# A change to a kernel

A Trainium2 kernel in raw Bass for eight cores. Each change is traced through the code before it is run; then its result is given, and at the end why.

## The inputs

From the reference program:

~~~python
kernel_name = 'mk_macaron_d1_jaxref_1024_153f2c'
def setup_inputs(seed: int = 0):
    np.random.seed(seed)
    _w = jnp.asarray
    def _L0_attn_setup():
        import jax, jax.numpy as jnp
        import numpy as np
        B, S, D = (4, 4096, 1024)
        C = 8.0
        key = jax.random.key(seed)
        k_x, k_wa, k_wx, k_ba, k_bx, k_lam = jax.random.split(key, 6)
        x = jax.random.normal(k_x, (B, S, D), dtype=jnp.float32)
        std = 1.0 / np.sqrt(D)
        Wa = jax.random.normal(k_wa, (D, D), dtype=jnp.float32) * std
        Wx = jax.random.normal(k_wx, (D, D), dtype=jnp.float32) * std
        ba = jax.random.normal(k_ba, (D,), dtype=jnp.float32) * 0.02
        bx = jax.random.normal(k_bx, (D,), dtype=jnp.float32) * 0.02
        u = jax.random.uniform(k_lam, (D,), dtype=jnp.float32, minval=0.9, maxval=0.999)
        Lam = -jnp.log(jnp.power(u, -1.0 / C) - 1.0)
        return {'x': x, 'Wa': Wa, 'Wx': Wx, 'ba': ba, 'bx': bx, 'Lam': Lam}
    _L0_attn_in = _L0_attn_setup()
    def _L0_ffn_setup():
        import jax, jax.numpy as jnp
        import numpy as np
        EPS = 1e-05
        def rmsnorm(x):
            return x * jax.lax.rsqrt(jnp.mean(x * x, axis=-1, keepdims=True) + EPS)
        def act_quant(x):
            scale = 127.0 / jnp.clip(jnp.max(jnp.abs(x), axis=-1, keepdims=True), 1e-05)
            q = jnp.clip(jnp.round(x * scale), -128.0, 127.0) / scale
            return x + jax.lax.stop_gradient(q - x)
        def weight_quant(w):
            scale = 1.0 / jnp.clip(jnp.mean(jnp.abs(w)), 1e-05)
            q = jnp.clip(jnp.round(w * scale), -1.0, 1.0) / scale
            return w + jax.lax.stop_gradient(q - w)
        def bitlinear(x, w, b):
            xq = act_quant(rmsnorm(x))
            wq = weight_quant(w)
            return jnp.einsum('bsd,fd->bsf', xq, wq) + b
        key = jax.random.key(seed)
        k0, k1, k2 = jax.random.split(key, 3)
        B, S, D, F = (2, 8192, 1024, 4096)
        x = jax.random.normal(k0, (B, S, D), dtype=jnp.float32)
        w1 = jax.random.normal(k1, (F, D), dtype=jnp.float32) * (1.0 / np.sqrt(D))
        b1 = jnp.zeros((F,), dtype=jnp.float32)
        w2 = jax.random.normal(k2, (D, F), dtype=jnp.float32) * (1.0 / np.sqrt(F))
        b2 = jnp.zeros((D,), dtype=jnp.float32)
        return {'x': x, 'w1': w1, 'b1': b1, 'w2': w2, 'b2': b2}
    _L0_ffn_in = _L0_ffn_setup()
    _d = {
        "L0_attn_x": _L0_attn_in["x"],
        "L0_attn_Wa": _L0_attn_in["Wa"],
        "L0_attn_Wx": _L0_attn_in["Wx"],
        "L0_attn_ba": _L0_attn_in["ba"],
        "L0_attn_bx": _L0_attn_in["bx"],
        "L0_attn_Lam": _L0_attn_in["Lam"],
        "L0_ffn_w1": _L0_ffn_in["w1"],
        "L0_ffn_b1": _L0_ffn_in["b1"],
        "L0_ffn_w2": _L0_ffn_in["w2"],
        "L0_ffn_b2": _L0_ffn_in["b2"],
    }
    _x0 = _d["L0_attn_x"]
    _d["L0_attn_x"] = jax.random.normal(jax.random.fold_in(jax.random.key(seed), 1), (16, 4096, 1024), dtype=_x0.dtype)
    del _x0
    return _d
~~~

## The kernel

This version passes the check below. Parts that the changes do not touch are left out, as marked.

~~~python
import numpy as np
import ml_dtypes
from contextlib import ExitStack
import concourse.bass as bass
import concourse.mybir as mybir
from concourse.bass_utils import run_bass_kernel_spmd
F32 = mybir.dt.float32
BF16 = mybir.dt.bfloat16
F16 = mybir.dt.float16
F8 = mybir.dt.float8e4
I8 = mybir.dt.int8
AF = mybir.ActivationFunctionType
ALU = mybir.AluOpType
AX = mybir.AxisListType
D = 1024
F = 4096
NCORES = 8
EPS = 1e-5
C_GRIF = 8.0
ENGINES = ("sync", "tensor", "vector", "scalar", "gpsimd")
class Sched:
    DONE = {"tensor": "sT", "vector": "sV", "scalar": "sS", "gpsimd": "sG"}
    def __init__(self, nc, semnames):
        self.nc = nc
        self.sems = {}
        self.count = {n: 0 for n in semnames}
        self.semnames = semnames
        self.q = {e: [] for e in ENGINES}
        self.entry = {}
    def make_sems(self, stack):
        for n in self.semnames:
            self.sems[n] = stack.enter_context(self.nc.semaphore(n))
    def fence(self, toks):
        self.entry = {e: list(toks) for e in ENGINES}
    def queue(self, eng, fn, sem, n, waits):
        waits = [w for w in list(waits) + self.entry.pop(eng, []) if w is not None]
        for s, v in waits:
            if v > self.count[s]:
                raise AssertionError(f"wait on future {s}: {v} > {self.count[s]}")
        self.q[eng].append((tuple(waits), fn, sem, n))
        self.count[sem] += n
        return (sem, self.count[sem])
    def put(self, eng, fn, waits=()):
        return self.queue(eng, fn, self.DONE[eng], 1, waits)
    def dma(self, sem, dst, src, waits=()):
        return self.queue("sync", lambda q: q.dma_start(dst, src), sem, 16, waits)
    def tok(self, sem):
        return (sem, self.count[sem])
    def flush(self, block):
# ... lines 50 to 53 left out
            def body(engine, ops=ops):
                passed = {}
                for waits, fn, sem, n in ops:
                    for s, v in waits:
                        if passed.get(s, 0) >= v:
                            continue
                        engine.wait_ge(self.sems[s], v)
                        passed[s] = v
                    fn(engine).then_inc(self.sems[sem], n)
            getattr(block, eng)(body)
        self.q = {e: [] for e in ENGINES}
def build_program(B_core=2, S_seq=4096):
    NTOK = B_core * S_seq
    GPERSEQ = S_seq // 128
    nc = bass.Bass("TRN2", target_bir_lowering=False)
    x_in = nc.dram_tensor("L0_attn_x", [B_core, S_seq, D], F32, kind="ExternalInput").ap()
    wa_in = nc.dram_tensor("L0_attn_Wa", [D, D], F32, kind="ExternalInput").ap()
    wx_in = nc.dram_tensor("L0_attn_Wx", [D, D], F32, kind="ExternalInput").ap()
    ba_in = nc.dram_tensor("L0_attn_ba", [D], F32, kind="ExternalInput").ap()
    bx_in = nc.dram_tensor("L0_attn_bx", [D], F32, kind="ExternalInput").ap()
    lam_in = nc.dram_tensor("L0_attn_Lam", [D], F32, kind="ExternalInput").ap()
    w1_in = nc.dram_tensor("L0_ffn_w1", [F, D], F32, kind="ExternalInput").ap()
    b1_in = nc.dram_tensor("L0_ffn_b1", [F], F32, kind="ExternalInput").ap()
    w2_in = nc.dram_tensor("L0_ffn_w2", [D, F], F32, kind="ExternalInput").ap()
    b2_in = nc.dram_tensor("L0_ffn_b2", [D], F32, kind="ExternalInput").ap()
    id_f_in = nc.dram_tensor("ident_f32", [128, 128], F32, kind="ExternalInput").ap()
    nc.dram_tensor("ident_f16", [128, 128], F16, kind="ExternalInput")
    id_b_in = nc.dram_tensor("ident_bf16", [128, 128], BF16, kind="ExternalInput").ap()
    y_out = nc.dram_tensor("y", [B_core, S_seq, D], F32, kind="ExternalOutput").ap()
    xs1 = nc.dram_tensor("xs1", [B_core, S_seq, D], F32, kind="Internal").ap()
    xs2 = nc.dram_tensor("xs2", [B_core, S_seq, D], F32, kind="Internal").ap()
    wg = nc.dram_tensor("wg", [8, 128, 2 * D], BF16, kind="Internal").ap()
    sch = Sched(nc, ["sC", "sW", "sLA", "sLB", "sOA", "sOB", "sGL", "sGO", "sWA", "sWB", "sWC",
                     "sT", "sV", "sS", "sG"]
                + [f"sR{i}" for i in range(34)] + [f"sH{i}" for i in range(6)])
    put, dma = sch.put, sch.dma
    def gtile(g):
        return g // GPERSEQ, (g % GPERSEQ) * 128
    with ExitStack() as top:
        sch.make_sems(top)
        sb = lambda name, shape, dt=F32: top.enter_context(nc.sbuf_tensor(name, shape, dt))
        w1T = sb("w1T", [128, 8 * F], F8)
        w2T = sb("w2T", [128, 32 * D], F8)
        ident_f = sb("ident_f", [128, 128])
        ident_b = sb("ident_b", [128, 128], BF16)
        nhalf = sb("nhalf", [128, 1])
        coef_h = sb("coef_h", [128, 8])
        ba_h = sb("ba_h", [128, 8])
        bx_h = sb("bx_h", [128, 8])
        carry = sb("carry", [128, 8])
        wM1 = sb("wM1", [128, 1])
        wM2h = sb("wM2h", [128, 1])
        sw1 = sb("sw1", [128, 1])
        sw2 = sb("sw2", [128, 1])
        def weights(early):
            NB = 26
            with ExitStack() as ph:
                psb = lambda n, shape, dt=F32: ph.enter_context(
                    nc.sbuf_tensor("p0" + n, shape, dt))
                ring = [psb(f"_ring{i}", [128, 1024]) for i in range(NB)]
                junk = psb("_junk", [128, 1024], BF16)
                t8 = [psb(f"_t8{i}", [128, 1024], I8) for i in range(4)]
                ones = psb("_ones", [128, 128])
                sums = psb("_sums", [128, 64])
                tot = psb("_tot", [128, 4])
                vec8 = [psb(f"_vec{i}", [8, 128]) for i in range(3)]
                pq = [ph.enter_context(nc.psum_tensor(f"p0_q{i}", [128, 1024], BF16))
                      for i in range(4)]
                pc = ph.enter_context(nc.psum_tensor("p0_c", [128, 512], F32))
                buf = [r[:] for r in ring]
                buf += [w2T[:, i * 4096:(i + 1) * 4096].bitcast(F32) for i in range(8)]
                put("vector", lambda v: v.memset(nhalf[:], -0.5))
                t_ones = put("vector", lambda v: v.memset(ones[:], 1.0))
                slot_free = [None] * len(buf)
                slot_load = [None] * len(buf)
                issued = [0]
                st = {}
                def load_to(i, src):
                    slot_load[i] = dma(f"sR{i}", buf[i], src, [slot_free[i], slot_load[i]])
                    return i, slot_load[i]
                def fetch(src):
                    i = issued[0] % NB
                    issued[0] += 1
                    return load_to(i, src) + (issued[0],)
                def abs_sum(i, ld, n):
                    if n % 2 == 0:
                        t = put("scalar", lambda s: s.activation(
                            junk[:], buf[i], AF.Abs, accum_out=sums[:, n:n + 1]),
                            waits=[ld, st.get("junk")])
                        st["junk"] = t
                    else:
                        t = put("vector", lambda v: v.tensor_reduce(
                            sums[:, n:n + 1], buf[i], axis=AX.X, op=ALU.add,
                            apply_absolute_value=True), waits=[ld])
                    slot_free[i] = t
                    st["sum" + t[0]] = t
                def mean(n0, sw, wm, deq, c):
                    a = put("vector", lambda v: v.reduce_sum(
                        tot[:, c:c + 1], sums[:, n0:n0 + 32], axis=AX.X),
                        waits=[st["sumsS"], st["sumsV"]])
                    a = put("tensor", lambda t: t.matmul(
                        pc[:, c:c + 1], ones[:], tot[:, c:c + 1], start=True, stop=True),
                        waits=[a, t_ones])
                    a = put("vector", lambda v: v.tensor_scalar(
                        tot[:, c + 2:c + 3], pc[:, c:c + 1], 1.0 / (F * D), EPS,
                        op0=ALU.mult, op1=ALU.max), waits=[a])
                    st["pc"] = a
                    t_s = put("vector", lambda v: v.reciprocal(sw[:], tot[:, c + 2:c + 3]),
                              waits=[a])
                    put("vector", lambda v: v.tensor_single_scalar(
                        wm[:], tot[:, c + 2:c + 3], deq, op=ALU.mult), waits=[a])
                    return t_s
                def ternary(i, ld, sw, t_s, n, dst, on_vector):
                    b = n % 4
                    t_q = put("vector", lambda v: v.tensor_single_scalar(
                        t8[b][:], buf[i], sw[:], op=ALU.mult),
                        waits=[ld, t_s, st.get("tmm%d" % b)])
                    slot_free[i] = t_q
                    words = t8[b][:].bitcast(BF16)
                    for k in range(4):
                        t_m = put("tensor", lambda t, k=k: t.transpose(
                            pq[b][:, k * 128:(k + 1) * 128],
                            words[:, k * 128:(k + 1) * 128], ident_b[:]),
                            waits=[t_q, t_c, st.get("tev%d" % b)] if k == 0 else [])
                    st["tmm%d" % b] = t_m
                    src = pq[b][:, 0:512].bitcast(I8).rearrange("p (k c i) -> p k i c", k=4, i=2)
                    out = dst.rearrange("p (k i) c -> p k i c", i=2)
                    if on_vector:
                        t_e = put("vector", lambda v: v.tensor_scalar(
                            out, src, 1.0, -1.0, op0=ALU.min, op1=ALU.max,
                            saturate=False), waits=[t_m])
                    else:
                        t_e = put("scalar", lambda s: s.activation(
                            out, src, AF.Sign, saturate=False), waits=[t_m])
                    st["tev%d" % b] = t_e
                w1r = w1T[:].rearrange("p (k f) -> p k f", k=8)
                w2r = w2T[:].rearrange("p (k d) -> p k d", k=32)
                def rows1(c):
                    return w1_in[c * 128:(c + 1) * 128, :]
                def rows2(c):
                    d, f = c // 4 * 128, c % 4 * 1024
                    return w2_in[d:d + 128, f:f + 1024]
                def dst1(c):
                    return w1r[:, :, c * 128:(c + 1) * 128]
                def dst2(c):
                    db, fq = c // 4, c % 4
                    return w2r[:, fq * 8:(fq + 1) * 8, db * 128:(db + 1) * 128]
                held = {}
                for c in range(32):
                    held[c] = load_to(NB + c, rows1(c)) if c < 8 else fetch(rows1(c))[:2]
                    abs_sum(*held[c], c)
                dma("sC", ident_f[:], id_f_in)
                dma("sC", ident_b[:], id_b_in)
                for i, vin in enumerate((lam_in, ba_in, bx_in)):
                    dma("sC", vec8[i][:], vin.rearrange("(c p) -> c p", p=128))
                t_c = sch.tok("sC")
                t_s1 = mean(0, sw1, wM1, 1.0 / 127.0, 0)
                n = 0
                held2 = {}
                for c in list(range(8, 32)) + list(range(8)):
                    ternary(*held[c], sw1, t_s1, n, dst1(c), n % 8 == 7)
                    held2[n] = fetch(rows2(n))
                    abs_sum(*held2[n][:2], 32 + n)
                    n += 1
                for i, (dst, mul) in enumerate(((coef_h, 1.0), (ba_h, 0.5), (bx_h, 0.5))):
                    t_v = put("tensor", lambda t, i=i: t.transpose(
                        pc[:, 8 + i * 8:16 + i * 8], vec8[i][:], ident_f[0:8, 0:8]),
                        waits=[t_c, st["pc"]])
                    t_v = put("vector", lambda v, i=i, dst=dst, mul=mul:
                              v.tensor_single_scalar(dst[:], pc[:, 8 + i * 8:16 + i * 8],
                                                     mul, op=ALU.mult), waits=[t_v])
                    st["pc"] = t_v
                    if i == 0:
                        t_l = t_v
                t_l = put("scalar", lambda s: s.activation(
                    coef_h[:], coef_h[:], AF.Exp, scale=-1.0), waits=[t_l])
                t_l = put("scalar", lambda s: s.activation(
                    coef_h[:], coef_h[:], AF.Ln, bias=1.0), waits=[t_l])
                put("vector", lambda v: v.tensor_single_scalar(
                    coef_h[:], coef_h[:], -0.5 * C_GRIF, op=ALU.mult), waits=[t_l])
                early()
                t_s2 = mean(32, sw2, wM2h, 0.5 / 127.0, 1)
                late = [c for c in range(32) if issued[0] - held2[c][2] < NB]
                again = [c for c in range(32) if c not in late]
                for c in late:
                    ternary(*held2[c][:2], sw2, t_s2, n, dst2(c), n % 3 == 2)
                    n += 1
                    if again:
                        e = again.pop(0)
                        held2[e] = fetch(rows2(e))
                        late.append(e)
            return [sch.tok(s) for s in ("sT", "sV", "sS")]
        def plan():
            n_tiles = NTOK // 128
            n1 = n3 = 0
            slots = []
            while n3 < n_tiles:
                i = len(slots)
                due = n1 < n_tiles and 1 + 3 * (n1 // 2) - (n1 % 2 == 0) <= i
                if not due and n3 < n_tiles and i >= 5 + 3 * (n3 // 2) + 6 and n3 < n1:
                    slots.append((3, n3))
                    n3 += 1
                elif n1 < n_tiles:
                    slots.append((1, n1))
                    n1 += 1
                else:
                    slots.append(None)
            return slots
        def stream_phase():
            NX = 4
            NW = 3
            TW = 256
            NG = NTOK // TW
            PERSEQ = S_seq // TW
            slots = plan()
            tiles = [s for s in slots if s is not None]
            tile_at = {}
            for j, s in enumerate(slots):
                if s is not None:
                    tile_at[j] = len(tile_at)
            with ExitStack() as ph:
                psb = lambda n, shape, dt=F32: ph.enter_context(nc.sbuf_tensor(n, shape, dt))
                b2c = psb("f_b2c", [128, D])
                xb = [psb(f"f_xb{i}", [128, D]) for i in range(NX)]
                xc = psb("f_xc", [128, D])
                q1 = psb("f_q1", [128, D], I8)
                q1T = [psb(f"f_q1T{i}", [128, D], F16) for i in range(2)]
                bnb = psb("f_bnb", [128, 12])
                cols = [psb(f"f_col{i}", [128, 32]) for i in range(3)]
                aux = [ph.enter_context(nc.psum_tensor(f"aux{i}", [128, 512], F32))
                       for i in range(2)]
                with nc.Block("stream") as blk:
                    T = [dict() for _ in tiles]
                    G = [dict() for _ in range(NG)]
# ... lines 288 to 293 left out
                    def tile(j):
                        return tile_at.get(j)
                    def before(n, k):
                        return T[n - k] if n >= k else {}
                    def next_aux():
                        i = aux_n[0] % 2
                        aux_n[0] += 1
                        return i
                    def col(n, i, w=1):
                        return cols[n % 3][:, i:i + w]
                    MEAN, VAR, MX1, S1, VV, KK, C1, GM, MX2, S2, SQ, MS, RS, C2 = (
                        0, 1, 2, 3, 4, 5, 6, 8, 12, 13, 14, 16, 17, 18)
                    def load(n):
                        kind, m = tiles[n]
                        waits = [before(n, NX).get("stored"), before(n, 2).get("load")]
                        if kind == 3:
                            waits.append(G[m // 2]["stored"])
                        b, r = gtile(m)
                        T[n]["load"] = dma("sLA" if n % 2 == 0 else "sLB", xb[n % NX][:],
                                           (x_in if kind == 1 else xs2)[b, r:r + 128, :], waits)
                    def stats(n):
                        tj = T[n]
                        x = xb[n % NX]
                        prev3 = before(n, 3)
                        put("vector", lambda v: v.bn_stats(bnb[:, 0:6], x[:, 0:512]),
                            waits=[tj["load"], before(n, 1).get("mv")])
                        a = put("vector", lambda v: v.bn_stats(bnb[:, 6:12], x[:, 512:1024]))
                        mv = put("vector", lambda v: v.bn_aggr(col(n, MEAN, 2), bnb[:]),
                                 waits=[a, prev3.get("out"), prev3.get("c2"), prev3.get("q2")])
                        tj["mv"] = mv
                        tj["xc"] = put("vector", lambda v: v.tensor_single_scalar(
                            xc[:], x[:], col(n, MEAN), op=ALU.subtract),
                            waits=[mv, before(n, 1).get("q1")])
                        tj["xb2"] = put("gpsimd", lambda g: g.tensor_tensor(
                            x[:], x[:], b2c[:], op=ALU.add), waits=tok_b2 + [tj["xc"]])
                    def quant1(n):
                        tj = T[n]
                        mx = put("vector", lambda v: v.reduce_max(
                            col(n, MX1), xc[:], axis=AX.X, apply_absolute_value=True),
                            waits=[tj["xc"]])
                        a = put("vector", lambda v: v.tensor_scalar(
                            col(n, S1), col(n, MX1), 1e-10, 1.0 / 127.0,
                            op0=ALU.max, op1=ALU.mult), waits=[mx])
                        s1 = put("vector", lambda v: v.reciprocal(col(n, S1), col(n, S1)),
                                 waits=[a])
                        tj["q1"] = put("scalar", lambda s: s.activation(
                            q1[:], xc[:], AF.Copy, scale=col(n, S1)),
                            waits=[s1, before(n, 1).get("t1")])
                        a = put("gpsimd", lambda g: g.tensor_scalar(
                            col(n, VV), col(n, VAR), 1.0 + EPS, EPS * EPS,
                            op0=ALU.mult, op1=ALU.add), waits=[tj["mv"]])
                        a = put("gpsimd", lambda g: g.tensor_tensor(
                            col(n, KK), col(n, VV), nhalf[:], op=ALU.pow), waits=[a])
                        a = put("gpsimd", lambda g: g.tensor_scalar(
                            col(n, C1), col(n, MX1), col(n, KK), EPS,
                            op0=ALU.mult, op1=ALU.max), waits=[a, mx])
                        tj["c1"] = put("gpsimd", lambda g: g.tensor_tensor(
                            col(n, C1), col(n, C1), wM1[:], op=ALU.mult), waits=[a])
                    def transp(src, blocks, dst, waits_pe, waits_act):
                        i = next_aux()
                        words = src.bitcast(BF16)
                        out = aux[i][:].bitcast(BF16)
                        for c in range(blocks):
                            a = put("tensor", lambda t, c=c: t.transpose(
                                out[:, c * 128:(c + 1) * 128],
                                words[:, c * 128:(c + 1) * 128], ident_b[:]),
                                waits=(waits_pe + aux_free[i]) if c == 0 else [])
                        pair = out[:, 0:blocks * 128].bitcast(I8).rearrange(
                            "p (c t i) -> p c i t", t=128, i=2)
# ... lines 363 to 367 left out
                    def t1(n):
                        T[n]["t1"], T[n]["q1T"] = transp(
                            q1[:], 4, q1T[n % 2][:], [T[n]["q1"]], [before(n, 2).get("mm1")])
                    def mm1(n, p):
                        tj = T[n]
                        i = p % 2
# ... lines 374 to 382 left out
                        tj["mm1"] = a
                    def evict1(n, p):
                        tj = T[n]
                        prev = before(n, 1)
                        i = p % 2
                        sl = slice(p * 1024, (p + 1) * 1024)
                        ev = put("vector", lambda v: v.scalar_tensor_tensor(
                            hg[:, sl], pm[i][:], col(n, C1), b1c[:, sl],
                            op0=ALU.mult, op1=ALU.add),
                            waits=[tj["mm1"], tj["c1"], prev.get("q2"), prev.get("sq"), tok_b1])
                        pm_free[i] = ev
                        tj["gelu%d" % p] = put("scalar", lambda s: s.activation(
                            hg[:, sl], hg[:, sl], AF.Gelu), waits=[ev])
                    def gmax(n, p):
                        sl = slice(p * 1024, (p + 1) * 1024)
                        T[n]["gm"] = put("vector", lambda v: v.reduce_max(
                            col(n, GM + p), hg[:, sl], axis=AX.X, apply_absolute_value=True),
                            waits=[T[n]["gelu%d" % p]])
                    def square(n, hf):
                        tj = T[n]
                        sl = slice(hf * 2048, (hf + 1) * 2048)
                        tj["sq"] = put("scalar", lambda s: s.activation(
                            sqj[:], hg[:, sl], AF.Square, accum_out=col(n, SQ + hf)),
                            waits=[tj["gelu%d" % (2 * hf + 1)], tj.get("sq"),
                                   before(n, 1).get("sq")])
                    def scale2(n):
                        tj = T[n]
                        mx = put("vector", lambda v: v.reduce_max(
                            col(n, MX2), col(n, GM, 4), axis=AX.X), waits=[tj["gm"]])
                        a = put("vector", lambda v: v.tensor_scalar(
                            col(n, S2), col(n, MX2), 1e-5 * EPS ** 0.5, 1.0 / 127.0,
                            op0=ALU.max, op1=ALU.mult), waits=[mx])
                        tj["s2"] = put("vector", lambda v: v.reciprocal(
                            col(n, S2), col(n, S2)), waits=[a])
                        tj["mx2"] = mx
                    def quant2(n, p):
                        sl = slice(p * 1024, (p + 1) * 1024)
                        T[n]["q2"] = put("vector", lambda v: v.tensor_single_scalar(
                            q2[:, sl], hg[:, sl], col(n, S2), op=ALU.mult),
                            waits=[T[n]["s2"], before(n, 1).get("t2")])
                    def scale2b(n):
                        tj = T[n]
                        a = put("gpsimd", lambda g: g.tensor_tensor(
                            col(n, MS), col(n, SQ), col(n, SQ + 1), op=ALU.add),
                            waits=[tj["sq"]])
                        a = put("gpsimd", lambda g: g.tensor_scalar(
                            col(n, MS), col(n, MS), 1.0 / F, EPS, op0=ALU.mult, op1=ALU.add),
# ... lines 430 to 432 left out
                        a = put("gpsimd", lambda g: g.tensor_scalar(
                            col(n, C2), col(n, MX2), col(n, RS), EPS,
                            op0=ALU.mult, op1=ALU.max), waits=[a, tj["mx2"]])
                        tj["c2"] = put("gpsimd", lambda g: g.tensor_tensor(
                            col(n, C2), col(n, C2), wM2h[:], op=ALU.mult), waits=[a])
                    def t2(n, g):
                        T[n]["t2"], T[n]["q2T%d" % g] = transp(
                            q2[:, g * 2048:(g + 1) * 2048], 8,
                            q2T[:, g * 2048:(g + 1) * 2048],
                            [T[n]["q2"]], [before(n, 1).get("mm2")])
# ... lines 443 to 469 left out
                            done1[m] = tj["stored"]
                    gate_prep = {}
                    def g_before(t):
                        return G[t - 1] if t >= 1 else gate_prep
                    def gate_fetch(u):
                        src, c = (wa_in, wx_in)[u // 8], u % 8
                        gate_prep["load%d" % u] = dma(
                            "sH%d" % (u % 6), raw[u % 6], src[c * 128:(c + 1) * 128, :],
                            [gate_prep.get("load%d" % (u - 6)), gate_prep.get("cast%d" % (u - 6))])
                    def gate_piece(u):
                        i = next_aux()
                        h = u % 2
                        a = put("vector", lambda v: v.tensor_copy(half16[h], raw[u % 6]),
                                waits=[gate_prep["load%d" % u], gate_prep.get("tr%d" % (u - 2))])
                        gate_prep["cast%d" % u] = a
                        out = aux[i][:].bitcast(BF16)
                        for k in range(8):
                            b = put("tensor", lambda t, k=k: t.transpose(
                                out[:, k * 128:(k + 1) * 128],
                                half16[h][:, k * 128:(k + 1) * 128], ident_b[:]),
                                waits=[a] + aux_free[i] if k == 0 else [])
                        gate_prep["tr%d" % u] = b
                        e = put("scalar", lambda s: s.copy(staged[h], out),
                                waits=[b, gate_prep.get("wg%d" % (u - 2))])
                        aux_free[i] = [e]
                        gate_prep["wg%d" % u] = dma(
                            "sWA" if h == 0 else "sWB",
                            wg[u % 8, :, u // 8 * D:(u // 8 + 1) * D], staged[h],
                            [e, gate_prep.get("wg%d" % (u - 2))])
                        gate_prep["scan0"] = gate_prep["scan1"] = a
                        gate_prep["gates"] = b
                        if u + 6 < 16:
                            gate_fetch(u + 6)
                    def g_rows(ap, t):
                        b, r = gtile(2 * t)
                        return ap[b, r:r + TW, :].rearrange("(m p) d -> p m d", p=128)
                    def g_load(t):
                        waits = [done1[2 * t], done1[2 * t + 1], g_before(t).get("load")]
                        if t >= 2:
                            waits.append(G[t - 2]["stored"])
                        G[t]["load"] = dma("sGL", xg[t % 2][:].rearrange("p (m d) -> p m d", m=2),
                                           g_rows(xs1, t), waits)
                    wg_load = [None] * NW
                    wg_free = [None] * NW
                    def g_weights(t, c):
                        i = (8 * t + c) % NW
                        wg_load[i] = dma(("sWA", "sWB", "sWC")[i], gw[i][:], wg[c],
                                         [wg_free[i], wg_load[i], gate_prep["wg14"],
                                          gate_prep["wg15"]])
                    def g_stats(t, m):
# ... lines 520 to 522 left out
                        put("vector", lambda v: v.bn_stats(gbn[:, o:o + 6], x[:, 0:512]),
                            waits=[G[t]["load"], g_before(t).get("mv%d" % m)])
                        a = put("vector", lambda v: v.bn_stats(gbn[:, o + 6:o + 12],
                                                               x[:, 512:1024]))
# ... lines 527 to 533 left out
                    def g_norm(t, m):
                        x = xg[t % 2][:, m * D:(m + 1) * D]
                        cl = gcol[m]
                        last = G[t].get("tin0") if m == 1 else g_before(t).get("tin1")
                        G[t]["xn%d" % m] = put("vector", lambda v: v.tensor_scalar(
                            xn[:], x, cl[:, 0:1], cl[:, 3:4],
                            op0=ALU.subtract, op1=ALU.mult),
                            waits=[G[t]["rs%d" % m], last])
                    def g_tr_in(t, m, h):
                        i = next_aux()
                        for c in range(4):
                            k = h * 4 + c
                            a = put("tensor", lambda q, c=c, k=k: q.transpose(
                                aux[i][:, c * 128:(c + 1) * 128],
                                xn[:, k * 128:(k + 1) * 128], ident_f[:]),
                                waits=[G[t]["xn%d" % m]] + aux_free[i] if c == 0 else [])
                        G[t]["tin%d" % m] = a
                        src = aux[i][:].rearrange("p (k w) -> p k w", k=4)
# ... lines 552 to 588 left out
                    def half(h):
                        return slice(h * 4 * TW, (h + 1) * 4 * TW)
                    def g_decay(t, h):
                        for c in range(4 * h, 4 * h + 4):
                            sl = slice(c * TW, (c + 1) * TW)
                            a = put("scalar", lambda s, sl=sl, c=c: s.activation(
                                ar[:, sl], ar[:, sl], AF.Exp, scale=coef_h[:, c:c + 1],
                                bias=coef_h[:, c:c + 1]), waits=[G[t]["bi%d" % h]])
                        G[t]["a%d" % h] = a
                    def g_root(t, h):
                        last = G[t].get("b0") if h == 1 else g_before(t).get("b1")
                        a = put("scalar", lambda s: s.activation(
                            sq[:], ar[:, half(h)], AF.Square),
                            waits=[G[t]["a%d" % h], last, gate_prep["wg14"], gate_prep["wg15"]])
                        G[t]["s%d" % h] = put("scalar", lambda s: s.activation(
                            sq[:], sq[:], AF.Sqrt, scale=-0.25, bias=0.25), waits=[a])
                    def g_gated(t, h):
                        G[t]["p%d" % h] = put("vector", lambda v: v.scalar_tensor_tensor(
                            bi[:, half(h)], bi[:, half(h)], 1.0, xnT[:, half(h)],
                            op0=ALU.add, op1=ALU.mult),
                            waits=[G[t]["bi%d" % h], G[t]["xnT%d" % h]])
# ... lines 610 to 626 left out
                    def g_tr_out(t, m, h):
                        i = next_aux()
                        for c in range(4):
                            o = (h * 4 + c) * TW + m * 128
                            a = put("tensor", lambda q, c=c, o=o: q.transpose(
                                aux[i][:, c * 128:(c + 1) * 128],
                                xnT[:, o:o + 128], ident_f[:]),
                                waits=[G[t]["scan%d" % h]] + aux_free[i] if c == 0 else [])
                        G[t]["tout%d" % h] = a
                        o = m * D + h * 512
                        x = xg[t % 2]
                        e = put("vector", lambda v: v.tensor_tensor(
                            x[:, o:o + 512], aux[i][:], x[:, o:o + 512], op=ALU.add),
                            waits=[a, G[t]["xn%d" % m]])
                        aux_free[i] = [e]
                        G[t]["added"] = e
                    def g_store(t):
                        G[t]["stored"] = dma("sGO", g_rows(xs2, t),
                                             xg[t % 2][:].rearrange("p (m d) -> p m d", m=2),
                                             [G[t]["added"], g_before(t).get("stored")])
                    def recur(j, at):
                        if j < 4 and at >= 0:
                            gate_piece(4 * j + at)
                        if j == 4 and at == 0:
                            for c in range(NW):
                                g_weights(0, c)
                        if j < 2:
                            return
                        t, stage = (j - 5) // 3, (j - 5) % 3
                        live = 0 <= t < NG
                        if stage == 0:
                            if at in (0, 1) and 1 <= t <= NG:
                                g_tr_out(t - 1, at, 1)
                                if at == 1:
                                    g_store(t - 1)
                            if live and at == 2:
                                g_tr_in(t, 0, 0)
                                g_tr_in(t, 0, 1)
                                g_norm(t, 1)
                            if live and at == 3:
                                g_tr_in(t, 1, 0)
                                g_tr_in(t, 1, 1)
                            if at == 3 and t + 1 < NG:
                                g_load(t + 1)
                        elif stage == 1:
                            if live and at >= 0:
                                for c in ((0, 1, 2), (3, 4, 5), (6, 7), ())[at]:
                                    g_gate(t, c)
                            if live and at == 1:
                                g_gated(t, 0)
                                g_decay(t, 0)
                                g_root(t, 0)
                            if at in (0, 1) and t + 1 < NG:
                                g_stats(t + 1, at)
                            if at == 2 and t + 1 < NG:
                                g_norm(t + 1, 0)
                            if live and at == 2:
                                g_scan(t, 0)
                        elif live:
                            if at == -1:
                                g_decay(t, 1)
                                g_gated(t, 1)
                            if at == 0:
                                g_root(t, 1)
                            if at == 1:
                                g_scan(t, 1)
                            if at == 2:
                                g_tr_out(t, 0, 0)
                                g_tr_out(t, 1, 0)
                    def ahead(j):
                        if tile(j) is not None:
                            load(tile(j))
                    def early():
                        ahead(0)
                        ahead(1)
                        dma("sC", b2c[:], bass.AP(b2_in.tensor, 0, [[0, 128], [1, D]]))
                        tok_b2.append(put("gpsimd", lambda g: g.tensor_single_scalar(
                            b2c[:], b2c[:], 0.5, op=ALU.mult), waits=[sch.tok("sC")]))
                        stats(0)
                        quant1(0)
                        t1(0)
                    sch.fence(weights(early))
                    b1c = psb("f_b1c", [128, F])
                    hg = psb("f_h", [128, F])
                    sqj = psb("f_sqj", [128, 2048], BF16)
                    q2 = psb("f_q2", [128, F], I8)
                    q2T = psb("f_q2T", [128, F], F16)
                    xg = [psb(f"g_xg{i}", [128, 2 * D]) for i in range(2)]
                    xn = psb("g_xn", [128, D])
                    xnT = psb("g_xnT", [128, 8 * TW])
                    xnB = psb("g_xnB", [128, 8 * TW], BF16)
                    ar = psb("g_ar", [128, 8 * TW])
# ... lines 719 to 722 left out
                    gcol = [psb(f"g_col{i}", [128, 8]) for i in range(2)]
                    pm = [ph.enter_context(nc.psum_tensor(f"f_pm{i}", [128, 1024], F32))
                          for i in range(2)]
                    po = ph.enter_context(nc.psum_tensor("f_po", [128, 1024], F32))
                    xnT_r = xnT[:].rearrange("p (k w) -> p k w", k=8)
                    xnB_r = xnB[:].rearrange("p (k w) -> p k w", k=8)
                    raw = [r[:, i * D:(i + 1) * D] for r in (xnT, ar, bi) for i in range(2)]
                    half16 = [xnB[:, i * D:(i + 1) * D] for i in range(2)]
                    staged = [sq[:].bitcast(BF16)[:, i * D:(i + 1) * D] for i in range(2)]
                    dma("sC", b1c[:], bass.AP(b1_in.tensor, 0, [[0, 128], [1, F]]))
                    tok_b1 = sch.tok("sC")
                    for u in range(len(raw)):
                        gate_fetch(u)
                    for j in range(len(slots) + 1):
                        cur, nxt, pre = tile(j), tile(j + 1), tile(j - 1)
                        ahead(j + 2)
                        if cur is not None:
                            mm1(cur, 0)
                            evict1(cur, 0)
                        if nxt is not None:
# ... lines 743 to 788 left out
        with nc.Block("fin") as blk:
            @blk.sync
            def _(q):
                for s in ("sOA", "sOB", "sGO"):
                    q.wait_ge(sch.sems[s], sch.count[s])
                q.nop()
    return nc
_NC_CACHE = {}
def _get_nc(B_core, S_seq):
    key = (B_core, S_seq)
    if key not in _NC_CACHE:
        _NC_CACHE[key] = build_program(B_core, S_seq)
    return _NC_CACHE[key]
def kernel(L0_attn_x, L0_attn_Wa, L0_attn_Wx, L0_attn_ba, L0_attn_bx, L0_attn_Lam,
           L0_ffn_w1, L0_ffn_b1, L0_ffn_w2, L0_ffn_b2):
    x = np.ascontiguousarray(np.asarray(L0_attn_x, dtype=np.float32))
    B, S, _ = x.shape
# ... lines 806 to 830 left out
~~~

## The check

Each version is built for the chip and then run in the instruction-level simulator with its race detector on. The run must end, and the outputs must be finite and agree with the reference within bounds. A version can fail by a data race, a semaphore race, a deadlock, NaN or inf, wrong values, a read of memory that it has not written, or a refusal by the build. The simulator fills memory that was never written with NaN and refuses most reads of bytes that still belong to an earlier tile.

## Change 1, to the kernel above

~~~diff
--- before.py
+++ after.py
@@ -85,7 +85,7 @@
     wg = nc.dram_tensor("wg", [8, 128, 2 * D], BF16, kind="Internal").ap()
     sch = Sched(nc, ["sC", "sW", "sLA", "sLB", "sOA", "sOB", "sGL", "sGO", "sWA", "sWB", "sWC",
                      "sT", "sV", "sS", "sG"]
-                + [f"sR{i}" for i in range(34)] + [f"sH{i}" for i in range(6)])
+                + [f"sR{i}" for i in range(32)] + [f"sH{i}" for i in range(6)])
     put, dma = sch.put, sch.dma
     def gtile(g):
         return g // GPERSEQ, (g % GPERSEQ) * 128
@@ -105,8 +105,9 @@
         wM2h = sb("wM2h", [128, 1])
         sw1 = sb("sw1", [128, 1])
         sw2 = sb("sw2", [128, 1])
-        def weights(early):
-            NB = 26
+        def weights(spare, begin, early):
+            NB = 22
+            LAG = 6
             with ExitStack() as ph:
                 psb = lambda n, shape, dt=F32: ph.enter_context(
                     nc.sbuf_tensor("p0" + n, shape, dt))
@@ -122,6 +123,7 @@
                 pc = ph.enter_context(nc.psum_tensor("p0_c", [128, 512], F32))
                 buf = [r[:] for r in ring]
                 buf += [w2T[:, i * 4096:(i + 1) * 4096].bitcast(F32) for i in range(8)]
+                buf += spare
                 put("vector", lambda v: v.memset(nhalf[:], -0.5))
                 t_ones = put("vector", lambda v: v.memset(ones[:], 1.0))
                 slot_free = [None] * len(buf)
@@ -163,7 +165,7 @@
                     put("vector", lambda v: v.tensor_single_scalar(
                         wm[:], tot[:, c + 2:c + 3], deq, op=ALU.mult), waits=[a])
                     return t_s
-                def ternary(i, ld, sw, t_s, n, dst, on_vector):
+                def rounded(i, ld, sw, t_s, n):
                     b = n % 4
                     t_q = put("vector", lambda v: v.tensor_single_scalar(
                         t8[b][:], buf[i], sw[:], op=ALU.mult),
@@ -176,15 +178,17 @@
                             words[:, k * 128:(k + 1) * 128], ident_b[:]),
                             waits=[t_q, t_c, st.get("tev%d" % b)] if k == 0 else [])
                     st["tmm%d" % b] = t_m
+                def clipped(n, dst, on_vector):
+                    b = n % 4
                     src = pq[b][:, 0:512].bitcast(I8).rearrange("p (k c i) -> p k i c", k=4, i=2)
                     out = dst.rearrange("p (k i) c -> p k i c", i=2)
                     if on_vector:
                         t_e = put("vector", lambda v: v.tensor_scalar(
                             out, src, 1.0, -1.0, op0=ALU.min, op1=ALU.max,
-                            saturate=False), waits=[t_m])
+                            saturate=False), waits=[st["tmm%d" % b]])
                     else:
                         t_e = put("scalar", lambda s: s.activation(
-                            out, src, AF.Sign, saturate=False), waits=[t_m])
+                            out, src, AF.Sign, saturate=False), waits=[st["tmm%d" % b]])
                     st["tev%d" % b] = t_e
                 w1r = w1T[:].rearrange("p (k f) -> p k f", k=8)
                 w2r = w2T[:].rearrange("p (k d) -> p k d", k=32)
@@ -200,7 +204,7 @@
                     return w2r[:, fq * 8:(fq + 1) * 8, db * 128:(db + 1) * 128]
                 held = {}
                 for c in range(32):
-                    held[c] = load_to(NB + c, rows1(c)) if c < 8 else fetch(rows1(c))[:2]
+                    held[c] = load_to(NB + c, rows1(c)) if c < 10 else fetch(rows1(c))[:2]
                     abs_sum(*held[c], c)
                 dma("sC", ident_f[:], id_f_in)
                 dma("sC", ident_b[:], id_b_in)
@@ -208,13 +212,18 @@
                     dma("sC", vec8[i][:], vin.rearrange("(c p) -> c p", p=128))
                 t_c = sch.tok("sC")
                 t_s1 = mean(0, sw1, wM1, 1.0 / 127.0, 0)
-                n = 0
                 held2 = {}
-                for c in list(range(8, 32)) + list(range(8)):
-                    ternary(*held[c], sw1, t_s1, n, dst1(c), n % 8 == 7)
-                    held2[n] = fetch(rows2(n))
-                    abs_sum(*held2[n][:2], 32 + n)
-                    n += 1
+                order1 = list(range(10, 32)) + list(range(10))
+                for n in range(32 + LAG):
+                    if n < 32:
+                        rounded(*held[order1[n]], sw1, t_s1, n)
+                        held2[n] = fetch(rows2(n))
+                    if n == 2:
+                        begin()
+                    if 2 <= n < 34:
+                        clipped(n - 2, dst1(order1[n - 2]), n % 8 == 7)
+                    if n >= LAG:
+                        abs_sum(*held2[n - LAG][:2], 32 + n - LAG)
                 for i, (dst, mul) in enumerate(((coef_h, 1.0), (ba_h, 0.5), (bx_h, 0.5))):
                     t_v = put("tensor", lambda t, i=i: t.transpose(
                         pc[:, 8 + i * 8:16 + i * 8], vec8[i][:], ident_f[0:8, 0:8]),
@@ -233,15 +242,16 @@
                     coef_h[:], coef_h[:], -0.5 * C_GRIF, op=ALU.mult), waits=[t_l])
                 early()
                 t_s2 = mean(32, sw2, wM2h, 0.5 / 127.0, 1)
-                late = [c for c in range(32) if issued[0] - held2[c][2] < NB]
-                again = [c for c in range(32) if c not in late]
-                for c in late:
-                    ternary(*held2[c][:2], sw2, t_s2, n, dst2(c), n % 3 == 2)
-                    n += 1
-                    if again:
-                        e = again.pop(0)
-                        held2[e] = fetch(rows2(e))
-                        late.append(e)
+                order2 = [c for c in range(32) if issued[0] - held2[c][2] < NB]
+                again = [c for c in range(32) if c not in order2]
+                order2 += again
+                for n in range(32 + 2):
+                    if n < 32:
+                        rounded(*held2[order2[n]][:2], sw2, t_s2, 32 + n)
+                    if n >= 2:
+                        clipped(30 + n, dst2(order2[n - 2]), n % 4 == 3)
+                    if n < len(again):
+                        held2[again[n]] = fetch(rows2(again[n]))
             return [sch.tok(s) for s in ("sT", "sV", "sS")]
         def plan():
             n_tiles = NTOK // 128
@@ -273,6 +283,7 @@
                     tile_at[j] = len(tile_at)
             with ExitStack() as ph:
                 psb = lambda n, shape, dt=F32: ph.enter_context(nc.sbuf_tensor(n, shape, dt))
+                b1c = psb("f_b1c", [128, F])
                 b2c = psb("f_b2c", [128, D])
                 xb = [psb(f"f_xb{i}", [128, D]) for i in range(NX)]
                 xc = psb("f_xc", [128, D])
@@ -389,7 +400,7 @@
                         ev = put("vector", lambda v: v.scalar_tensor_tensor(
                             hg[:, sl], pm[i][:], col(n, C1), b1c[:, sl],
                             op0=ALU.mult, op1=ALU.add),
-                            waits=[tj["mm1"], tj["c1"], prev.get("q2"), prev.get("sq"), tok_b1])
+                            waits=[tj["mm1"], tj["c1"], prev.get("q2"), prev.get("sq")] + tok_b2)
                         pm_free[i] = ev
                         tj["gelu%d" % p] = put("scalar", lambda s: s.activation(
                             hg[:, sl], hg[:, sl], AF.Gelu), waits=[ev])
@@ -476,12 +487,16 @@
                         gate_prep["load%d" % u] = dma(
                             "sH%d" % (u % 6), raw[u % 6], src[c * 128:(c + 1) * 128, :],
                             [gate_prep.get("load%d" % (u - 6)), gate_prep.get("cast%d" % (u - 6))])
+                    def gate_cast(u):
+                        if u < 16:
+                            gate_prep["cast%d" % u] = put("vector", lambda v: v.tensor_copy(
+                                half16[u % 2], raw[u % 6]),
+                                waits=[gate_prep["load%d" % u], gate_prep.get("tr%d" % (u - 2))])
                     def gate_piece(u):
+                        gate_cast(u + 1)
                         i = next_aux()
                         h = u % 2
-                        a = put("vector", lambda v: v.tensor_copy(half16[h], raw[u % 6]),
-                                waits=[gate_prep["load%d" % u], gate_prep.get("tr%d" % (u - 2))])
-                        gate_prep["cast%d" % u] = a
+                        a = gate_prep["cast%d" % u]
                         out = aux[i][:].bitcast(BF16)
                         for k in range(8):
                             b = put("tensor", lambda t, k=k: t.transpose(
@@ -645,9 +660,11 @@
                                              xg[t % 2][:].rearrange("p (m d) -> p m d", m=2),
                                              [G[t]["added"], g_before(t).get("stored")])
                     def recur(j, at):
-                        if j < 4 and at >= 0:
-                            gate_piece(4 * j + at)
-                        if j == 4 and at == 0:
+                        if j == 1 and at == -1:
+                            gate_cast(0)
+                        if 1 <= j < 5 and at >= 0:
+                            gate_piece(4 * (j - 1) + at)
+                        if j == 5 and at == 0:
                             for c in range(NW):
                                 g_weights(0, c)
                         if j < 2:
@@ -696,17 +713,18 @@
                     def ahead(j):
                         if tile(j) is not None:
                             load(tile(j))
-                    def early():
+                    def begin():
                         ahead(0)
                         ahead(1)
+                        dma("sC", b1c[:], bass.AP(b1_in.tensor, 0, [[0, 128], [1, F]]))
                         dma("sC", b2c[:], bass.AP(b2_in.tensor, 0, [[0, 128], [1, D]]))
+                    def early():
                         tok_b2.append(put("gpsimd", lambda g: g.tensor_single_scalar(
                             b2c[:], b2c[:], 0.5, op=ALU.mult), waits=[sch.tok("sC")]))
                         stats(0)
                         quant1(0)
                         t1(0)
-                    sch.fence(weights(early))
-                    b1c = psb("f_b1c", [128, F])
+                    sch.fence(weights([xb[2][:], xb[3][:]], begin, early))
                     hg = psb("f_h", [128, F])
                     sqj = psb("f_sqj", [128, 2048], BF16)
                     q2 = psb("f_q2", [128, F], I8)
@@ -729,8 +747,6 @@
                     raw = [r[:, i * D:(i + 1) * D] for r in (xnT, ar, bi) for i in range(2)]
                     half16 = [xnB[:, i * D:(i + 1) * D] for i in range(2)]
                     staged = [sq[:].bitcast(BF16)[:, i * D:(i + 1) * D] for i in range(2)]
-                    dma("sC", b1c[:], bass.AP(b1_in.tensor, 0, [[0, 128], [1, F]]))
-                    tok_b1 = sch.tok("sC")
                     for u in range(len(raw)):
                         gate_fetch(u)
                     for j in range(len(slots) + 1):
~~~

### Trace

1. The hunks, in order.
- Semaphores: `sR0..sR33` become `sR0..sR31`.
- `weights(spare, begin, early)`: `NB` 26 to 22, `LAG = 6`.
- `buf += spare`: `xb[2]`, `xb[3]` become `buf[30]`, `buf[31]`.
- `ternary` splits into `rounded` (`t8`, `pq`) and `clipped` (`pq` to `w1T`/`w2T`), linked by `st["tmm%d"]`.
- w1 loads: `c < 10` to slots 22..31, the rest to the ring.
- w1 loop: `clipped` lags 2, `abs_sum` lags 6, `begin()` at n = 2.
- w2 loop: `order2`, `again`, refetch after `rounded`.
- `b1c` allocated before `weights`; `evict1` waits on `tok_b2`.
- `gate_cast` split from `gate_piece`; `recur` shifts one slot.
- `begin`/`early` split; the `b1c` DMA moves into `begin`; `tok_b1` goes.

2. Slots and semaphores. `buf` holds 22 + 8 + 2 = 32 entries, matching `sR0..sR31`. `load_to(NB + c)` for c = 0..9 gives 22..31. c = 10..31 gives 22 fetches into slots 0..21, `issued` = 22. `xb` is [128, 1024] fp32, the shape of a ring slot. SBUF during `weights` loses 16 KiB of ring and gains 16 KiB of `b1c`; the stream phase holds the same tensors as before.

3. w1 loop, fetches. At n, `rounded` reads `held[order1[n]]`: slot n for n < 22. It sets `slot_free[i] = t_q`, then `fetch` takes slot `(22 + n) % 22`.
- n = 0..21: slot n, waiting on the `t_q` just queued. The earlier `abs_sum` on that slot is covered since `t_q` waits on `t_s1`, which follows `mean` waiting on `sumsS` and `sumsV`.
- n = 22..31: slots 0..9, holding w2 chunks 0..9. Does the refetch overwrite a chunk before `abs_sum` reads it? `abs_sum` of chunk k is queued at n = k + 6 and sets `slot_free`; the refetch comes at k + 22 and waits on it. Closed by `[slot_free[i], slot_load[i]]`.

4. `pq` and `t8` rotation. `rounded(n)` transposes into `pq[n % 4]` after `st.get("tev%d")`. `clipped(n - 4)` is queued at iteration n − 2, so the token is the right one. `clipped(n - 2)` reads `st["tmm"]` for b = (n − 2) % 4, last set at iteration n − 2; `rounded(n - 1)` and `rounded(n)` set other keys. In the second loop the indices run 32..63 and `clipped(30 + n)` starts at 32; `rounded(32)` waits on `tev0` from `clipped(28)`. Each `pq` is 2 KiB, one bank, so reader and TensorE never share one unordered.

5. w2 loop. `issued` = 54, `held2[c][2]` = 23 + c, so `31 - c < 22` gives c = 10..31. `again` = 0..9. At n = 0, `rounded` reads chunk 10 in slot 10, then the fetch takes slot 54 % 22 = 10 and waits on that `t_q`. At n = 9 slot 19 likewise. At n = 22..31 `held2[0..9]` are the refetched slots 10..19. Chunks 22..31 sit in slots 0..9, untouched. All 32 chunks are clipped, n − 2 = 0..31.

6. `w2T` aliasing. `buf[22..29]` are read by vector `rounded` at n = 22..29 of the w1 loop. The first `w2T` write is `clipped(32)` on ScalarE, waiting on transposes that wait on a later vector `t_q`; `sV` counts completions of a FIFO queue, so those reads are finished.

7. `xb[2]`, `xb[3]` reuse. Last read at n = 30, 31 by `rounded`. `load(2)` waits on `load(0)`; `before(2, 4)` is empty. The cover is the fence: the first sync DMA after `sch.fence` is now `gate_fetch(0)`, which pops `self.entry` with `sT`, `sV`, `sS`, and `ahead(2)` is issued behind that wait. Closed.

8. `sC` increments. Five DMAs (`ident_f`, `ident_b`, three `vec8`) are queued with no waits, and `t_c = ("sC", 80)`. `begin()` adds `b1c` (to 96) and `b2c` (to 112), also with no waits. Can 80 be met by increments of those two? The Trainium skill, "DMA: Bandwidth & Descriptors", states that completion is not FIFO per issuing engine and that a later DMA on a shared semaphore can fill the count of an earlier one. So the issue of the `b1c` DMA must be ordered behind a wait that saw 80.

9. Sync queue order ahead of `b1c`: the five `sC` DMAs, fetches n = 0, 1, 2, `load(0)`, `load(1)`. Their waits:
- fetch n waits on `t_q` of `rounded(n)` and `slot_load`.
- `t_q` waits on `[ld, t_s, st.get("tmm%d" % b)]`. For n = 0, 1, 2 the keys `tmm0`, `tmm1`, `tmm2` are unset, so it is `ld` and `t_s1` only.
- `t_s1` depends on TensorE's `mean` matmul, waiting on `a` and `t_ones`; it precedes the first transpose, so it carries no `t_c`.
- Vector work before `t_q(2)`: memsets, `abs_sum`, `mean`, three roundings. `clipped(0)` comes after `begin()`.
- `load(0)`, `load(1)`: `before(n, NX)` and `before(n, 2)` are empty.

The only waiter on 80 is the first transpose of `rounded(0)`, `waits=[t_q, t_c, ...]`, on TensorE, and no sync wait depends on it until fetch n = 4, whose `t_q` waits on `tmm0`. In the old code the `b2c` DMA sat in `early()`, behind all 32 fetches, and so behind that chain. With `begin()` at n = 2 the chain is cut: `b1c` and `b2c` increments are unordered with the wait for 80, and `ident_b` may be incomplete when the transposes read it. The gap is structural, whatever the timing.

10. `b1c` read. `early()` waits on `sch.tok("sC")` = 112, the final count of all seven DMAs. `evict1` waits on `tok_b2`, which follows that. Covered. `tok_b2` is defined in lines left out.

11. Gate pieces. `gate_cast(u + 1)` writes `half16[(u + 1) % 2]` after `tr(u - 1)`, its previous reader, and needs `load(u + 1)`, fetched at piece u − 5 or at the start. `gate_fetch(u + 6)` waits on `cast(u)`. `gate_cast(16)` is skipped. Piece 15 is at j = 4, at = 3, before `g_weights` at j = 5, at = 0. `scan0`/`gates` end as `cast15`/`tr15` before `g_tr_in(0)` at j = 5, at = 2. Python's `(j - 5) // 3` gives t = −1 for j = 2..4, as before. Whether `recur(1, -1)` is called, and the waits of `g_tr_in`, `g_gate` and `transp`, lie in lines left out.

12. Weighing. Slots, `pq` rotation, aliasing and gate preparation close on printed lines. The one open item is step 9: the wait `("sC", 80)` can be met by increments of the `b1c` and `b2c` DMAs, which nothing orders after it. It arises at the start of the w1 loop. A stale read of `ident_b` would be its consequence and ranks below it. The forecast is a semaphore race on `sC`.

Verdict before the run: it fails with a semaphore race (chance of passing: 22 in 100).

### Result

The version failed with a semaphore race.

~~~text
SemaphoreRace: SP (I-93) increments semaphore 100:sC from 80 to 96 and is not ordered after PE (I-1852)'s wait for it >= 80, which can be met by SP (I-77) (incremented it to 16), SP (I-78) (incremented it to 32), SP (I-79) (incremented it to 48), SP (I-80) (incremented it to 64), SP (I-81) (incremented it to 80) and also by SP (I-78) (incremented it to 32), SP (I-79) (incremented it to 48), SP (I-80) (incremented it to 64), SP (I-81) (incremented it to 80) and this update: on hardware the wait may pass after either.
~~~

## Trying a fix

Step 9 found this: SP I-93's 80-to-96 update of `sC` is the `b1c` DMA, unordered with the wait PE I-1852 for 80. The `b2c` DMA repeats the slip. Both need their own semaphore, which keeps the early issue.

~~~diff
--- before.py
+++ after.py
@@ -85,5 +85,5 @@
     wg = nc.dram_tensor("wg", [8, 128, 2 * D], BF16, kind="Internal").ap()
     sch = Sched(nc, ["sC", "sW", "sLA", "sLB", "sOA", "sOB", "sGL", "sGO", "sWA", "sWB", "sWC",
-                     "sT", "sV", "sS", "sG"]
+                     "sT", "sV", "sS", "sG", "sB"]
                 + [f"sR{i}" for i in range(32)] + [f"sH{i}" for i in range(6)])
     put, dma = sch.put, sch.dma
@@ -717,9 +717,9 @@
                         ahead(0)
                         ahead(1)
-                        dma("sC", b1c[:], bass.AP(b1_in.tensor, 0, [[0, 128], [1, F]]))
-                        dma("sC", b2c[:], bass.AP(b2_in.tensor, 0, [[0, 128], [1, D]]))
+                        dma("sB", b1c[:], bass.AP(b1_in.tensor, 0, [[0, 128], [1, F]]))
+                        dma("sB", b2c[:], bass.AP(b2_in.tensor, 0, [[0, 128], [1, D]]))
                     def early():
                         tok_b2.append(put("gpsimd", lambda g: g.tensor_single_scalar(
-                            b2c[:], b2c[:], 0.5, op=ALU.mult), waits=[sch.tok("sC")]))
+                            b2c[:], b2c[:], 0.5, op=ALU.mult), waits=[sch.tok("sB")]))
                         stats(0)
                         quant1(0)
~~~

`sC` now ends at 80, so only its five DMAs can meet that wait. `sB` has two increments and one printed wait, for 32, which needs both; `evict1` still follows through `tok_b2`. The version gains one semaphore and no memory. A left-out use of `sC` or a later fault hidden by the early stop remains possible, chiefly in the shifted gate pieces, but the printed waits there close. Chance of passing: 87 in 100.

The patched version passed the check.

The pass confirms the cure: `sC` stops at 80, and no order is added or part of the change given up. It was not run on a chip, and no hunk was run alone.

"Both need their own semaphore" is too strong: one shared `sB` serves both. From the printed lines, `if n == 4` would also do, since fetch 4, queued ahead of `begin()`, waits through `tmm0` for the transposes of `rounded(0)`, but it queues the DMAs of `begin()` two fetches later; it was not run.

## Why change 1 failed

The rule is that a later increment must be ordered after a wait it could help meet, or after the increments which that wait counted. In the earlier kernel `early()`, behind all 32 fetches, and `sch.fence` supplied that order.

A chip can be harmed: the Trainium skill, "DMA: Bandwidth & Descriptors", says a later DMA's engine completions can fill a shared count, so `ident_b` could be read partly landed.

The trace in hindsight. Steps 8 and 9 decided it.

A slip in step 9: "Vector work before `t_q(2)`: ... three roundings". Two precede it, `t_q(0)` and `t_q(1)`. The step's list of the sync queue also leaves out the 32 w1 loads ahead of the five `sC` DMAs; each is the first use of its slot and waits for nothing, so the conclusion stands.

Steps 10 and 11 rested on left-out lines: the definition of `tok_b2`, the call `recur(1, -1)`, the waits of `g_gate`, and those of `g_tr_in` and `transp` past their transposes, whose own waits are printed. So step 12 goes too far in saying that gate preparation closes on printed lines: the call that makes `gate_cast(0)` is not printed. The patched version leaves all of these as they were, and its pass settles those doubts for the simulator only. The stale `ident_b` read of step 12 is a consequence, not a second fault, and the patched version does not have it.

To carry over. When a change moves an increment or a wait of a shared semaphore, list for each wait on it the increments that the wait does not count. Check that each of these is still ordered after that wait, or after the increments that the wait counts; for a DMA, a chain of waits ahead of its issue gives that order.
